# Start of the kernel: order and queues of the first weight and activation loads, and warm-up matmuls on the tensor engine

A Trainium2 kernel in raw Bass, reviewed for correctness before it was run.

## The reference

~~~python
import numpy as np
import jax
import jax.numpy as jnp
def _softmax(x, axis=-1):
    return jax.nn.softmax(x, axis=axis)
def _gelu(x):
    return jax.nn.gelu(x, approximate=True)
def _silu(x):
    return jax.nn.silu(x)
def _sigmoid(x):
    return jax.nn.sigmoid(x)
def _layernorm(x, axis=-1, eps=1e-05):
    m = jnp.mean(x, axis=axis, keepdims=True)
    v = jnp.var(x, axis=axis, keepdims=True)
    return (x - m) / jnp.sqrt(v + eps)
def _scatter_add(tgt, idx, src, axis=0):
    return tgt.at[idx].add(src)
def _segment_sum(src, seg, n):
    return jax.ops.segment_sum(src, seg, n)
kernel_name = 'mk_decoder_postln_d1_seqx_r4_cb35d7'
def setup_inputs(seed: int=0):
    np.random.seed(seed)
    _w = jnp.asarray
    def _rec_inputs():
        import jax
        import jax.numpy as jnp
        _rk = jax.random.key(seed)
        x = -9.806e-05 + 1 * jax.random.normal(jax.random.fold_in(_rk, 1), (4, 1024, 256), jnp.float32)
        _lenS = 1024 - jax.random.randint(jax.random.fold_in(_rk, 7), (4,), 0, max(1, 1024 // 4) + 1, jnp.int32)
        _lenS2 = 64 - jax.random.randint(jax.random.fold_in(_rk, 8), (4,), 0, max(1, 64 // 4) + 1, jnp.int32)
        _ctx_1024P = jax.random.normal(jax.random.fold_in(_rk, 11), (4, 16, 256), jnp.float32)
        _ctx_1024c = jax.random.dirichlet(jax.random.fold_in(_rk, 511), 0.3 * jnp.ones((16,), jnp.float32), (4, 64))
        _ctx_1024t = jnp.einsum('bsk,bkd->bsd', _ctx_1024c, _ctx_1024P)
        _ctx_1024t = _ctx_1024t * jax.lax.rsqrt(jnp.mean(jnp.square(_ctx_1024t)) + 1e-12) * 0.953939
        ctx_1024 = -1.52775e-05 + 0.999936 * (_ctx_1024t + 0.3 * jax.random.normal(jax.random.fold_in(_rk, 611), (4, 64, 256), jnp.float32))
        return (x, ctx_1024)
    x, ctx_1024 = _rec_inputs()
    def _L0_attn_setup():
        import jax, jax.numpy as jnp
        import numpy as np
        LN_EPS = 1e-05
        def _forward(x, W_in, conv_w, conv_b, a_param, W_out, ln_w, ln_b):
            B, T, D = x.shape
            K = conv_w.shape[-1]
            proj = jnp.einsum('btd,ed->bte', x, W_in)
            gate, val = (proj[..., :D], proj[..., D:])
            g = jax.nn.sigmoid(gate)
            v = jax.lax.conv_general_dilated(val.transpose(0, 2, 1), conv_w, window_strides=(1,), padding=[(K // 2, K // 2)], feature_group_count=D, dimension_numbers=('NCH', 'OIH', 'NCH'))
            v = (v + conv_b[None, :, None]).transpose(0, 2, 1)
            a = jnp.tanh(a_param)
            gv = g * v
            def step(h, u):
                h = a * h + u
                return (h, h)
            h0 = jnp.zeros((B, D), dtype=x.dtype)
            _, y = jax.lax.scan(step, h0, gv.transpose(1, 0, 2))
            y = y.transpose(1, 0, 2)
            res = x + jnp.einsum('btd,ed->bte', y, W_out)
            mu = jnp.mean(res, axis=-1, keepdims=True)
            var = jnp.mean(jnp.square(res - mu), axis=-1, keepdims=True)
            return (res - mu) * jax.lax.rsqrt(var + LN_EPS) * ln_w + ln_b
        key = jax.random.key(seed)
        ks = jax.random.split(key, 6)
        B, T, D, K = (8, 512, 256, 5)
        x = jax.random.normal(ks[0], (B, T, D), dtype=jnp.float32)
        W_in = jax.random.normal(ks[1], (2 * D, D), dtype=jnp.float32) * (1.0 / np.sqrt(D))
        conv_w = jax.random.normal(ks[2], (D, 1, K), dtype=jnp.float32) * (1.0 / np.sqrt(K))
        conv_b = jax.random.normal(ks[3], (D,), dtype=jnp.float32) * 0.1
        a_param = jax.random.normal(ks[4], (D,), dtype=jnp.float32)
        W_out = jax.random.normal(ks[5], (D, D), dtype=jnp.float32) * (1.0 / np.sqrt(D))
        ln_w = jnp.ones((D,), dtype=jnp.float32)
        ln_b = jnp.zeros((D,), dtype=jnp.float32)
        return {'x': x, 'W_in': W_in, 'conv_w': conv_w, 'conv_b': conv_b, 'a_param': a_param, 'W_out': W_out, 'ln_w': ln_w, 'ln_b': ln_b}
    _L0_attn_all = _L0_attn_setup()
    _L0_attn_in = {k: v for k, v in _L0_attn_all.items() if k in ('W_in', 'conv_w', 'conv_b', 'a_param', 'W_out', 'ln_w', 'ln_b')}
    del _L0_attn_all
    def _L0_xattn_setup():
        import jax, jax.numpy as jnp
        import numpy as np
        D = 256
        NUM_ITERS = 3
        EPS = 1e-06
        SCALE = D ** (-0.5)
        def rmsnorm(x, w, eps=EPS):
            return x * jax.lax.rsqrt(jnp.mean(x * x, axis=-1, keepdims=True) + eps) * w
        def gru_cell(x, h, wih, whh, bih, bhh):
            gx = x @ wih.T + bih
            gh = h @ whh.T + bhh
            xr, xz, xn = jnp.split(gx, 3, axis=-1)
            hr, hz, hn = jnp.split(gh, 3, axis=-1)
            r = jax.nn.sigmoid(xr + hr)
            z = jax.nn.sigmoid(xz + hz)
            n = jnp.tanh(xn + r * hn)
            return (1.0 - z) * n + z * h
        key = jax.random.key(seed)
        ks = jax.random.split(key, 8)
        B, K, M, d = (8, 64, 1024, D)
        w_std = d ** (-0.5)
        return {'slots': jax.random.normal(ks[0], (B, K, d), jnp.float32), 'P': jax.random.normal(ks[1], (B, M, d), jnp.float32), 'Wq': jax.random.normal(ks[2], (d, d), jnp.float32) * w_std, 'Wk': jax.random.normal(ks[3], (d, d), jnp.float32) * w_std, 'Wv': jax.random.normal(ks[4], (d, d), jnp.float32) * w_std, 'gru_wih': jax.random.normal(ks[5], (3 * d, d), jnp.float32) * w_std, 'gru_whh': jax.random.normal(ks[6], (3 * d, d), jnp.float32) * w_std, 'gru_bih': jnp.zeros((3 * d,), jnp.float32), 'gru_bhh': jnp.zeros((3 * d,), jnp.float32), 'slot_norm_w': jnp.ones((d,), jnp.float32), 'input_norm_w': jnp.ones((d,), jnp.float32)}
    _L0_xattn_all = _L0_xattn_setup()
    _L0_xattn_in = {k: v for k, v in _L0_xattn_all.items() if k in ('Wq', 'Wk', 'Wv', 'gru_wih', 'gru_whh', 'gru_bih', 'gru_bhh', 'slot_norm_w', 'input_norm_w')}
    del _L0_xattn_all
    def _L0_ffn_setup():
        import jax, jax.numpy as jnp
        import numpy as np
        B, S, H, E = (2, 2048, 256, 8)
        SCALE = 0.5
        key = jax.random.key(seed)
        k1, k2 = jax.random.split(key)
        x = jax.random.normal(k1, (B, S, H), dtype=jnp.float32)
        gate_w = jax.random.normal(k2, (E, H), dtype=jnp.float32) * 0.02
        coeff = SCALE * (1.0 + 0.05 * jnp.arange(E, dtype=jnp.float32))
        expert_w = coeff[:, None, None] * jnp.eye(H, dtype=jnp.float32)
        return {'x': x, 'gate_w': gate_w, 'expert_w': expert_w}
    _L0_ffn_all = _L0_ffn_setup()
    _L0_ffn_in = {k: v for k, v in _L0_ffn_all.items() if k in ('gate_w', 'expert_w')}
    del _L0_ffn_all
    return {'x': x, 'ctx_1024': ctx_1024, 'L0_attn_W_in': _L0_attn_in['W_in'], 'L0_attn_conv_w': _L0_attn_in['conv_w'], 'L0_attn_conv_b': _L0_attn_in['conv_b'], 'L0_attn_a_param': _L0_attn_in['a_param'], 'L0_attn_W_out': _L0_attn_in['W_out'], 'L0_attn_ln_w': _L0_attn_in['ln_w'], 'L0_attn_ln_b': _L0_attn_in['ln_b'], 'L0_xattn_Wq': _L0_xattn_in['Wq'], 'L0_xattn_Wk': _L0_xattn_in['Wk'], 'L0_xattn_Wv': _L0_xattn_in['Wv'], 'L0_xattn_gru_wih': _L0_xattn_in['gru_wih'], 'L0_xattn_gru_whh': _L0_xattn_in['gru_whh'], 'L0_xattn_gru_bih': _L0_xattn_in['gru_bih'], 'L0_xattn_gru_bhh': _L0_xattn_in['gru_bhh'], 'L0_xattn_slot_norm_w': _L0_xattn_in['slot_norm_w'], 'L0_xattn_input_norm_w': _L0_xattn_in['input_norm_w'], 'L0_ffn_gate_w': _L0_ffn_in['gate_w'], 'L0_ffn_expert_w': _L0_ffn_in['expert_w']}
def reference(x, ctx_1024, L0_attn_W_in, L0_attn_conv_w, L0_attn_conv_b, L0_attn_a_param, L0_attn_W_out, L0_attn_ln_w, L0_attn_ln_b, L0_xattn_Wq, L0_xattn_Wk, L0_xattn_Wv, L0_xattn_gru_wih, L0_xattn_gru_whh, L0_xattn_gru_bih, L0_xattn_gru_bhh, L0_xattn_slot_norm_w, L0_xattn_input_norm_w, L0_ffn_gate_w, L0_ffn_expert_w):
    import jax
    import jax.numpy as jnp
    def _L0_attn_ref(x, W_in, conv_w, conv_b, a_param, W_out, ln_w, ln_b):
        import jax, jax.numpy as jnp
        import numpy as np
        LN_EPS = 1e-05
        def _forward(x, W_in, conv_w, conv_b, a_param, W_out, ln_w, ln_b):
            B, T, D = x.shape
            K = conv_w.shape[-1]
            proj = jnp.einsum('btd,ed->bte', x, W_in)
            gate, val = (proj[..., :D], proj[..., D:])
            g = jax.nn.sigmoid(gate)
            v = jax.lax.conv_general_dilated(val.transpose(0, 2, 1), conv_w, window_strides=(1,), padding=[(K // 2, K // 2)], feature_group_count=D, dimension_numbers=('NCH', 'OIH', 'NCH'))
            v = (v + conv_b[None, :, None]).transpose(0, 2, 1)
            a = jnp.tanh(a_param)
            gv = g * v
            def step(h, u):
                h = a * h + u
                return (h, h)
            h0 = jnp.zeros((B, D), dtype=x.dtype)
            _, y = jax.lax.scan(step, h0, gv.transpose(1, 0, 2))
            y = y.transpose(1, 0, 2)
            res = x + jnp.einsum('btd,ed->bte', y, W_out)
            mu = jnp.mean(res, axis=-1, keepdims=True)
            var = jnp.mean(jnp.square(res - mu), axis=-1, keepdims=True)
            return (res - mu) * jax.lax.rsqrt(var + LN_EPS) * ln_w + ln_b
        return _forward(x, W_in, conv_w, conv_b, a_param, W_out, ln_w, ln_b)
    def _L0_xattn_ref(slots, P, Wq, Wk, Wv, gru_wih, gru_whh, gru_bih, gru_bhh, slot_norm_w, input_norm_w):
        import jax, jax.numpy as jnp
        import numpy as np
        D = 256
        NUM_ITERS = 3
        EPS = 1e-06
        SCALE = D ** (-0.5)
        def rmsnorm(x, w, eps=EPS):
            return x * jax.lax.rsqrt(jnp.mean(x * x, axis=-1, keepdims=True) + eps) * w
        def gru_cell(x, h, wih, whh, bih, bhh):
            gx = x @ wih.T + bih
            gh = h @ whh.T + bhh
            xr, xz, xn = jnp.split(gx, 3, axis=-1)
            hr, hz, hn = jnp.split(gh, 3, axis=-1)
            r = jax.nn.sigmoid(xr + hr)
            z = jax.nn.sigmoid(xz + hz)
            n = jnp.tanh(xn + r * hn)
            return (1.0 - z) * n + z * h
        Pn = rmsnorm(P, input_norm_w)
        k_proj = Pn @ Wk.T
        v_proj = Pn @ Wv.T
        for _ in range(NUM_ITERS):
            sn = rmsnorm(slots, slot_norm_w)
            q_proj = sn @ Wq.T
            scores = jnp.einsum('bkd,bmd->bkm', q_proj, k_proj) * SCALE
            attn = jax.nn.softmax(scores, axis=-2)
            attn = attn / (jnp.sum(attn, axis=-1, keepdims=True) + EPS)
            updates = jnp.einsum('bkm,bmd->bkd', attn, v_proj)
            slots = gru_cell(updates, slots, gru_wih, gru_whh, gru_bih, gru_bhh)
        return slots
    def _L0_ffn_ref(x, gate_w, expert_w):
        import jax, jax.numpy as jnp
        import numpy as np
        B, S, H, E = (2, 2048, 256, 8)
        SCALE = 0.5
        scores = jnp.einsum('bsh,eh->bse', x, gate_w)
        chosen = jnp.argmax(scores, axis=-1)
        onehot = jax.nn.one_hot(chosen, gate_w.shape[0], dtype=x.dtype)
        expert_out = jnp.einsum('bsh,efh->bsef', x, expert_w)
        return x + jnp.einsum('bsef,bse->bsf', expert_out, onehot)
    x = _layernorm(x + _L0_attn_ref(x, L0_attn_W_in, L0_attn_conv_w, L0_attn_conv_b, L0_attn_a_param, L0_attn_W_out, L0_attn_ln_w, L0_attn_ln_b), axis=-1)
    x = _layernorm(x + _L0_xattn_ref(x, ctx_1024, L0_xattn_Wq, L0_xattn_Wk, L0_xattn_Wv, L0_xattn_gru_wih, L0_xattn_gru_whh, L0_xattn_gru_bih, L0_xattn_gru_bhh, L0_xattn_slot_norm_w, L0_xattn_input_norm_w), axis=-1)
    x = _layernorm(x + _L0_ffn_ref(x, L0_ffn_gate_w, L0_ffn_expert_w), axis=-1)
    return x
_drawn_inputs = setup_inputs
def setup_inputs(seed=0):
    import zlib
    import numpy as np
    out = dict(_drawn_inputs(seed))
    spreads = {'L0_attn_ln_w': (1.0, 0.2),
     'L0_attn_ln_b': (0.0, 0.1),
     'L0_xattn_gru_bih': (0.0, 0.1),
     'L0_xattn_gru_bhh': (0.0, 0.1),
     'L0_xattn_slot_norm_w': (1.0, 0.6),
     'L0_xattn_input_norm_w': (1.0, 0.2)}
    factors = {'L0_ffn_gate_w': 8.0}
    for name, (base, spread) in spreads.items():
        noise = np.random.default_rng([zlib.crc32(name.encode()), seed]).standard_normal(out[name].shape)
        drawn = base * np.exp(spread * noise) if base else spread * noise
        out[name] = jnp.asarray(drawn.astype(out[name].dtype))
    for name, factor in factors.items():
        out[name] = (out[name] * factor).astype(out[name].dtype)
    return out
~~~

## The kernel before

This version passed the check below.

Parts that the change does not touch are left out, as marked.

~~~python
from contextlib import ExitStack
import concourse.bass as bass
from concourse import mybir
ALU = mybir.AluOpType
ACT = mybir.ActivationFunctionType
F32 = mybir.dt.float32
F32R = mybir.dt.float32r
I32 = mybir.dt.int32
AX_X = mybir.AxisListType.X
P = 128
BANK = 512
EPS_LN = 1e-5
EPS_RMS = 1e-6
EPS_ATTN = 1e-6
B = 4
ITERS = 3
RSQRT_SEED = 0x5F3759DF
PASSES = ((0, 0), (1, 0), (0, 1))
def decoder_layer(nc, x, xT, ctxT, vecs, w_inT, w_outT, wq, wkT, wvT, wihT, whhT, gateT, expertT,
                  lnw, lnb, ident_in, order_in, out, x1_dram):
    TOK, D = x.shape
    M = ctxT.shape[1] // B
    T = TOK // B
    C = D // P
    J = T // BANK
    TJ = BANK // P
    NT = T // P
    G3 = wihT.shape[1]
    E = gateT.shape[1]
    K = 5
    HALO = K // 2
    V_CB, V_A, V_SN, V_IN, V_BIH, V_BHH = K, K + 1, K + 2, K + 3, K + 4, K + 7
    NV = K + 10
    STEPS = ITERS * B
    U = J * C
    SCALE = float(D) ** -0.5
    ROW = D + 2
    REGION = P + TOK
    NS = E + 1
    CW = P + NS
    NTL = TOK // P + E - 1
    TG = 3
    NG = NTL // TG
    SKIP = 65536
    assert NTL % TG == 0
    assert C == 2 and J == 2 and TJ == 4 and 2 * M == P and vecs.shape[2] == NV
    x_v = x.rearrange("(b t p) d -> p b t d", b=B, p=P)
    x1_f = x1_dram.rearrange("(p r) d -> p (r d)", p=P).rearrange("p (c b t) -> p c b t", c=C, b=B)
    out_v = out.rearrange("(b t p) d -> p b t d", b=B, p=P)
    xT_v = xT.rearrange("(c p) (b t) -> p c b t", p=P, b=B)
    rows = nc.dram_tensor("sorted_rows", (E * REGION + P, ROW), F32, kind="Internal").ap()
    ew_dram = nc.dram_tensor("expert_plus", (D, E * D), F32, kind="Internal").ap()
    pads = rows[0:E * REGION].rearrange("(e r) d -> r e d", e=E)[0:P]
    def corners(w, c):
        return bass.AP(w.tensor, c * P * (E * D + 1), [[E * D + 1, P], [D, E]])
    def chunks(w):
        return w.rearrange("(c p) n -> p c n", p=P)
    root = ExitStack()
    with root:
        def space(stack, side=None):
            def sb(name, shape, dt=F32):
                return stack.enter_context(nc.sbuf_tensor(name, shape, dt, side=side))
            return sb
        def sem(name):
            return root.enter_context(nc.semaphore(name))
        sb = space(root)
        psum = root.enter_context(nc.psum_tensor("psum", [P, 8, BANK], F32))
# ... lines 68 to 79 left out
        ones_h = sb("ones_halves", [P, P], F32R)
        mean_f = sb("mean_f", [P, P])
        order = sb("order", [P, E])
        epsc = sb("epsc", [P, 3])
        small = sb("small", [P, 4])
        consts_in, consts_set = sem("consts_in"), sem("consts_set")
        s_hi, s_lo, sq_done, ssum_done = sem("s_hi"), sem("s_lo"), sem("sq_done"), sem("ssum_done")
        def col(c, i):
            return vec[:, c, i:i + 1]
        def rsqrt_steps(eng, link, v, y, t, eps):
            link(eng.tensor_scalar(v, v, eps, None, ALU.add))
            link(eng.tensor_scalar(t.bitcast(I32), v.bitcast(I32), 1, None, ALU.logical_shift_right))
            link(eng.tensor_scalar(y.bitcast(I32), t.bitcast(I32), -1, RSQRT_SEED, ALU.mult, ALU.add))
            for _ in range(3):
                link(eng.tensor_tensor(t, y, y, ALU.mult))
                link(eng.scalar_tensor_tensor(out=t, in0=t, scalar=-0.5, in1=v, op0=ALU.mult, op1=ALU.mult))
                link(eng.scalar_tensor_tensor(out=y, in0=t, scalar=1.5, in1=y, op0=ALU.add, op1=ALU.mult))
        RSQRT_OPS = 12
        class Chain:
            def __init__(self, eng, s, base):
                self.eng, self.s, self.n = eng, s, base
            def __call__(self, ins):
                ins.then_inc(self.s, 1)
                self.n = self.n + 1
                self.eng.wait_ge(self.s, self.n)
        v1_in, g1_in, vec_in, xh_in = sem("v1_in"), sem("g1_in"), sem("vec_in"), sem("xh_in")
        pad_set, pad_saved = sem("pad_set"), sem("pad_saved")
        x_in = [sem(f"x_in_{i}") for i in range(2)]
        xt_in = [sem(f"xt_in_{i}") for i in range(2)]
        gate_mm, val_mm, gate_ev, val_ev = sem("gate_mm"), sem("val_mm"), sem("gate_ev"), sem("val_ev")
        tap_act, conv = sem("tap_act"), sem("conv")
        gated, gated_half, scanned = sem("gated"), sem("gated_half"), sem("scanned")
        out_mm, res_done, xb_done = sem("out_mm"), sem("res_done"), sem("xb_done")
        bn1, agg1, bn2, agg2, mul_done, add_done = (
            sem("bn1"), sem("agg1"), sem("bn2"), sem("agg2"), sem("mul_done"), sem("add_done"))
        ln_act, off1, off2 = sem("ln_act"), sem("off1"), sem("off2")
        n1_done, n2_done = sem("n1_done"), sem("n2_done")
        ms_step, rr_act, rr_mm = sem("ms_step"), sem("rr_act"), sem("rr_mm")
        x1_T, x1_ev, x1_hi, x1_lo = sem("x1_T"), sem("x1_ev"), sem("x1_hi"), sem("x1_lo")
        x1_rest, x1_low = sem("x1_rest"), sem("x1_low")
        x1_saved = [sem(f"x1_saved_{i}") for i in range(2)]
        cx_in, kv_in, wq_in, w2_in, w4_in = sem("cx_in"), sem("kv_in"), sem("wq_in"), sem("w2_in"), sem("w4_in")
        ctx_sq, ctx_ms, ctx_act, ctx_n = sem("ctx_sq"), sem("ctx_ms"), sem("ctx_act"), sem("ctx_n")
        kv_scaled, neg_set = sem("kv_scaled"), sem("neg_set")
        k_mm, k_ev, v_mm, v_ev = sem("k_mm"), sem("k_ev"), sem("v_mm"), sem("v_ev")
        fold_mm, fold_ev = sem("fold_mm"), sem("fold_ev")
        vp_mm, vp_hi, vp_sub, vp_lo = sem("vp_mm"), sem("vp_hi"), sem("vp_sub"), sem("vp_lo")
        wh_hi, wh_lo = sem("wh_hi"), sem("wh_lo")
        bias_set = sem("bias_set")
        score_mm, topped, exped, inverted = sem("score_mm"), sem("topped"), sem("exped"), sem("inverted")
# ... lines 130 to 192 left out
        R_B, Z_B, HN_B, XN_B, S_B = 0, 2, 4, 5, 6
        PAIRS = ITERS * 2
        QU = 2 * U
        NB = 2 * J
        LAST = PAIRS - 1
        UL = QU * LAST
        ew = full[:, :, 0:2, :].rearrange("p c b t -> p c (b t)")
        GROUPS = ((0, NT), (NT, NT), (2 * NT, NT), (3 * NT, TJ), (3 * NT + TJ, TJ))
        NGRP = len(GROUPS)
        BANK_OF = (6, 7, 6, 7, 6, 7, 6, 7, 6, 7, 6, 6, 7, 6, 7, 6, 7, 6, 7, 7, 6, 7, 6, 7, 7, 6, 7, 6, 7, 6, 4, 5)
        BEFORE = (None, None, 0, 1, 2, 3, 4, 5, 6, 7, 8, 10, None, 11, 12, 13, 14, 15, 16, 18, None, 19, 20, 21,
                  23, None, 24, 25, 26, 27, None, None)
        DEST_BEFORE = {12: 1, 20: 3, 25: 5}
        RANK_B = (7, 6, 6, 0, 0)
        RANK_AFTER = (9, 17, 22, None, 30)
        SOON = 3
        NSOON = 5 * TG
        NE = NSOON // TG
        NLAST = NTL - NSOON
# ... lines 212 to 259 left out
        sb1 = space(p1)
        wi = sb1("w_in", [P, C, 2 * D])
        xt = sb1("x_tm", [P, NT, D])
        wo = sb1("w_out", [P, C, D])
# ... lines 264 to 300 left out
        HG = G3 // 2
        BM = B * M
        CT = C * T
        H_AT, L_AT = 2 * CT, 2 * CT
        def matrix(flat, at_col, n):
            return flat[:, at_col:at_col + C * n].rearrange("p (c n) -> p c n", c=C)
        def by_tokens(v):
            return v.rearrange("p j (t d) -> p j t d", d=D)
        xF = [matrix(early_hi, CT, T), matrix(early_hi, H_AT + CT, T)]
        cvs = [matrix(early_lo, CT, T), full[:, :, B - 1, :]]
        val = matrix(early_lo, L_AT + CT, T + 2 * HALO)
# ... lines 312 to 321 left out
        GB, VB, OB = 0, 2, 4
        TBS = (6, 7, 0, 1)
        TAPS = K - 1
        H2 = NT // 2
        WINDOWS = ((0, 1, 1, 0), (0, 2, 2, 1), (1, 2, 0, 2), (0, 1, 3, 0), (1, 2, 0, 3), (0, 1, 4, 0), (1, 2, 0, 4))
        FIRST = (0, 1, 3, 5)
        SECOND = (1, 2, 4, 6)
        def turn_bank(i):
            return TBS[i % 4] if i < 2 * H2 else TBS[i % 2]
        def value_bank(i):
            return TBS[i % 2] if i < B else VB + i % 2
        def half(h):
            return slice(h * M, (h + 1) * M)
        def cols_of(j):
            return slice(j * BANK, (j + 1) * BANK)
        def tiles(j):
            return slice(j * TJ, (j + 1) * TJ)
        with nc.Block() as block:
            @block.sync
            def _(sp):
                def load_fm(b):
                    if b > 1:
                        sp.wait_ge(val_mm, J * C * (b - 1))
                        sp.wait_ge(gate_mm, J * C * (b - 1))
                    sp.dma_start(xF[b % 2], xT_v[:, :, b]).then_inc(x_in[b % 2], 16)
                def load_tm(b):
                    if b == 2:
                        sp.wait_ge(add_done, NT)
                    if b == B - 1:
                        sp.wait_ge(val_mm, J * C * B)
                        sp.wait_ge(gate_mm, J * C * B)
                    for j in range(J):
                        sp.dma_start(xts[b][:, j], x_v[:, b, tiles(j)]).then_inc(xt_in[b % 2], 16)
                def save(b):
                    for j in range(J):
                        sp.wait_ge(x1_ev, H2 * b + H2 // J * (j + 1))
                        sp.dma_start(x1_f[:, :, b, cols_of(j)], full[:, :, b, cols_of(j)]).then_inc(x1_saved[b // 2], 16)
                sp.dma_start(wi[:, :, D:2 * D], chunks(w_inT)[:, :, D:2 * D]).then_inc(v1_in, 16)
                sp.dma_start(xF[0][:, :, cols_of(0)], xT_v[:, :, 0, cols_of(0)]).then_inc(x_in[0], 16)
                sp.dma_start(vec[:], vecs).then_inc(vec_in, 16)
                sp.dma_start(xF[0][:, :, cols_of(1)], xT_v[:, :, 0, cols_of(1)]).then_inc(xh_in, 16)
                sp.dma_start(wi[:, :, 0:D], chunks(w_inT)[:, :, 0:D]).then_inc(g1_in, 16)
                sp.dma_start(whh_r, chunks(whhT)).then_inc(w2_in, 16)
                sp.dma_start(ident[:], ident_in).then_inc(consts_in, 16)
                load_fm(1)
                sp.dma_start(wo[:], chunks(w_outT)).then_inc(consts_in, 16)
                sp.dma_start(order[:], order_in).then_inc(consts_in, 16)
                sp.dma_start(lw[:], lnw.partition_broadcast(P)).then_inc(consts_in, 16)
                sp.dma_start(lb[:], lnb.partition_broadcast(P)).then_inc(consts_in, 16)
                sp.dma_start(cx, chunks(ctxT)).then_inc(cx_in, 16)
                load_tm(0)
                sp.dma_start(wk_r, chunks(wkT)).then_inc(kv_in, 16)
                sp.dma_start(wv_r, chunks(wvT)).then_inc(kv_in, 16)
                sp.dma_start(wq_r, chunks(wq)).then_inc(wq_in, 16)
                sp.dma_start(wih_r, chunks(wihT)).then_inc(w4_in, 16)
                load_fm(2)
                load_tm(1)
                sp.wait_ge(pad_set, 3)
                wide = pad.rearrange("p (e d) -> p e d", e=1).broadcast_to([P, E, ROW])
                sp.dma_start(pads, wide).then_inc(pad_saved, 16)
                sp.dma_start(rows[E * REGION:E * REGION + P], pad).then_inc(pad_saved, 16)
                load_fm(3)
                load_tm(2)
                load_tm(3)
# ... lines 386 to 395 left out
                for c in range(C):
                    sp.dma_start(corner[:, c], corners(expertT, c), allow_slow_non_contiguous=True).then_inc(gw_in, 16)
                sp.dma_start(eyeg[:, :, P:P + E], chunks(gateT)).then_inc(gw_in, 16)
                sp.dma_start(ew_dram, expertT).then_inc(plus_out, 16)
                sp.wait_ge(plus_out, 16)
                sp.wait_ge(corner_set, 1)
                for c in range(C):
                    sp.dma_start(corners(ew_dram, c), corner[:, c], allow_slow_non_contiguous=True).then_inc(plus_out, 16)
                sp.wait_ge(ss_mm, NB * (PAIRS - 2))
                sp.wait_ge(ssum_done, NB * (PAIRS - 2))
# ... lines 406 to 410 left out
                sp.wait_ge(plus_out, 16 * (C + 1))
                sp.dma_start(ew, chunks(ew_dram)).then_inc(ew_in, 16)
                for i in range(NB + 2, 2 * NB):
                    load_x1(i)
# ... lines 415 to 419 left out
                sp.wait_ge(base_set, 1)
                places = [row_of(i) for i in range(TG)]
                for g in range(SOON):
                    sp.wait_ge(row_out[g], 16 * GROUPS[g][1])
                for i in range(NSOON):
                    if i >= 4 * TG and i % TG == 0:
                        sp.wait_ge(turn_mm, i - 3 * TG)
                        sp.wait_ge(idx_done, i // TG - 3)
                    gather(i, places[i] if i < TG else row_of(i), gat_in[i // TG % 4])
                sp.wait_ge(base_set, 2)
                places = [row_of(NSOON + i) for i in range(TG)]
                for g in range(SOON, NGRP):
                    sp.wait_ge(row_out[g], 16 * GROUPS[g][1])
                for g in range(NE, NG):
                    sp.wait_ge(turn_mm, TG * (g - 3))
                    sp.wait_ge(idx_done, g - 3)
                    for t in range(TG):
                        i = TG * g + t
                        gather(i, places[t] if g == NE else row_of(i), gat_first[t] if g == NE else gat_in[g % 4])
                for r in range(4):
                    sp.wait_ge(out_saved[r], 16 * TG * len(range(r, NG, 4)))
            @block.scalar
            def _(act):
                def values(b, c):
                    n = C * b + c
                    if b > 0:
                        act.wait_ge(conv, TAPS * (n - C + 1))
                    for j in range(J):
                        act.wait_ge(val_mm, J * n + j + 1)
                        act.activation(val[:, c, HALO + j * BANK:HALO + (j + 1) * BANK],
                                       psum[:, VB + j, :], ACT.Copy).then_inc(val_ev, 1)
                    act.wait_ge(val_ev, J * n + J)
                    if b > 1:
                        act.wait_ge(scanned, n - 2 * C + 1)
                    act.activation(cvs[b % 2][:, c, :], val[:, c, 0:T], ACT.Identity, bias=col(c, V_CB),
                                   scale=col(c, 0)).then_inc(tap_act, 1)
                    if b > 1:
                        act.wait_ge(out_mm, NT * (b - 1))
                    for j in range(J):
                        act.wait_ge(gate_mm, J * n + j + 1)
                        act.activation(gates[:, b % 2, c, cols_of(j)], psum[:, GB + j, :],
                                       ACT.Sigmoid).then_inc(gate_ev, 1)
                def window(w):
                    lo, hi, n1, n2 = WINDOWS[w]
                    if w in (1, 2, 6):
                        act.preload_act_table_set("natural_log_exp_and_others")
                    if n1 > 0:
# ... lines 467 to 502 left out
                def keys_values():
# ... lines 504 to 506 left out
                    for c in range(C):
                        act.wait_ge(v_mm, c + 1)
                        twice = psum[:, OB + c, 0:BM].rearrange("p (b h m) -> p b h m", b=B, h=1).broadcast_to(
                            [P, B, 2, M])
                        act.activation(v_sb[:, c], twice, ACT.Copy).then_inc(v_ev, 1)
# ... lines 512 to 536 left out
                def low_slots(b):
                    for q in range(H2):
# ... lines 539 to 541 left out
                        act.activation(slots[1][:, :, b, tok_cols],
                                       psum[:, turn_bank(i), :].rearrange("p (c n) -> p c n", c=C),
                                       ACT.Copy).then_inc(x1_low, 1)
                def spread_roots(f, bank):
                    act.wait_ge(rr_mm, f + 1)
                    if f > 0:
                        act.wait_ge(attn_done, f)
                    act.activation(pair_banks(inv), psum[:, bank:bank + J, :], ACT.Copy).then_inc(rstd_done, 1)
                def first_exponentials():
                    act.wait_ge(topped, 2)
# ... lines 552 to 598 left out
                new_slots(1)
                spread_roots(0, OB)
                low_slots(1)
                value_high(6)
# ... lines 603 to 682 left out
                def normalise(p):
# ... lines 684 to 688 left out
                    for t in range(tiles_of.start, tiles_of.stop):
                        i = TG * g + t
                        act.activation(og[:, i % (4 * TG), :], expert_out(i), ACT.Identity,
                                       bias=nm3[:, r, t:t + 1], scale=rs3[:, r, t:t + 1]).then_inc(out_ready, 1)
                        if g < NE and t < TG - 1 and TG * g + 6 + t < NSOON:
                            copy_turned(TG * g + 6 + t)
                act.wait_ge(bias_set, C)
# ... lines 696 to 824 left out
                    normalise(g)
                for p in range(NE, NG + 1):
                    inverse(p)
                    normalise(p)
            @block.gpsimd
            def _(pool):
                def add_bias(b):
                    for q in range(H2):
                        j, a = 2 * q // TJ, 2 * q % TJ
                        part = xts[b][:, j, a:a + 2, :]
                        pool.wait_ge(res_done, H2 * b + q + 1)
                        bias = lb[:].rearrange("p (a d) -> p a d", a=1).broadcast_to([P, 2, D])
                        pool.tensor_tensor(part, part, bias, ALU.add).then_inc(xb_done, 1)
                def gate_product(b):
                    n = C * b
                    pool.wait_ge(gate_ev, J * n + J)
                    pool.wait_ge(conv, TAPS * (n + 1))
                    pool.tensor_tensor(cvs[b % 2][:, 0, :], cvs[b % 2][:, 0, :], gates[:, b % 2, 0, :],
                                       ALU.mult).then_inc(gated_half, 1)
                def scale_context():
                    pool.wait_ge(ctx_act, 2)
                    for c in range(C):
                        pool.tensor_tensor(cx[:, c, :], cx[:, c, :], crs, ALU.mult).then_inc(ctx_n, 1)
                pool.memset(mean_f[:], 1.0 / D)
                pool.memset(val[:, :, 0:HALO], 0.0).then_inc(consts_set, 1)
                pool.memset(val[:, :, HALO + T:], 0.0).then_inc(consts_set, 1)
                pool.memset(epsc[:, 0:1], EPS_RMS).then_inc(consts_set, 1)
                pool.memset(epsc[:, 1:2], EPS_ATTN).then_inc(consts_set, 1)
                pool.memset(epsc[:, 2:3], EPS_LN).then_inc(consts_set, 1)
                pool.memset(pad[:, 0:D], 0.0).then_inc(pad_set, 1)
                pool.memset(pad[:, D:D + 1], 1.0).then_inc(pad_set, 1)
                pool.memset(pad[:, D + 1:ROW].bitcast(I32), SKIP).then_inc(pad_set, 1)
                gate_product(0)
                pool.wait_ge(consts_in, 80)
                gate_product(1)
                scale_context()
                add_bias(0)
                gate_product(2)
                add_bias(1)
                gate_product(3)
                add_bias(2)
                add_bias(3)
                def difference(k, q):
                    h, j, c = place(q)
                    u = QU * k + q
                    pool.wait_ge(n_act, u + 1)
                    if u == 1:
# ... lines 872 to 910 left out
                def f32_iota(t, pattern, base, mult):
                    pool.iota(t, pattern, base=base, channel_multiplier=mult,
                              allow_small_or_imprecise_dtypes=True).then_inc(rc_set, 1)
                def count_tables():
                    pool.wait_ge(out_mm, NT * B)
# ... lines 916 to 960 left out
                    difference(k, 1)
                    low(k - 1, 3, 1)
                    for m in range(3):
                        difference(k, 2 * m + 2)
                        if later:
                            add_squares(k, m)
                            low(k, m, 0)
                        difference(k, 2 * m + 3)
                        if later:
                            low(k, m, 1)
                        else:
                            add_x1(m)
                add_x1(3)
                difference(LAST, 0)
                difference(LAST, 1)
                difference(LAST, 2)
                for g, (t0, n) in enumerate(GROUPS):
                    for t in range(t0, t0 + n):
                        send_row(t, g)
                for i in range(NTL):
                    send_out(i)
            @block.tensor
            def _(pe):
                def project(b, lo=0, hi=C):
                    pe.wait_ge(x_in[b % 2], 16 * (b // 2 + 1))
                    for c in range(lo, hi):
                        n = C * b + c
                        for bank, done, free, at_col in ((VB, val_mm, val_ev, D + c * P), (GB, gate_mm, gate_ev, c * P)):
                            if n == 0 and bank == GB:
                                pe.wait_ge(g1_in, 16)
                            for j in range(J):
                                if n == 0 and bank == VB and j == 1:
                                    pe.wait_ge(xh_in, 16)
                                if n > 0:
                                    pe.wait_ge(free, J * (n - 1) + j + 1)
                                for k in range(C):
                                    last = pe.matmul(psum[:, bank + j, :], wi[:, k, at_col:at_col + P],
                                                     xF[b % 2][:, k, cols_of(j)], start=k == 0, stop=k == C - 1)
                                last.then_inc(done, 1)
                def output(b, lo=0, hi=NT):
                    pe.wait_ge(scanned, C * b + C)
                    if b == B - 1:
                        pe.wait_ge(rstd_done, 1)
                    for t in range(lo, hi):
                        q = t // 2
                        if t % 2 == 0 and H2 * b + q > 1:
                            pe.wait_ge(res_done, H2 * b + q - 1)
                        if b == 1 and t == 0:
                            pe.wait_ge(v_ev, C)
                        for k in range(C):
                            last = pe.matmul(psum[:, OB + q % 2, (t % 2) * D:(t % 2 + 1) * D],
                                             gates[:, b % 2, k, t * P:(t + 1) * P], wo[:, k, :],
                                             start=k == 0, stop=k == C - 1)
                        last.then_inc(out_mm, 1)
                def transposes(b, lo=0, hi=NT):
# ... lines 1016 to 1019 left out
                    for t in range(lo, hi):
                        i = H2 * b + t // 2
                        pe.wait_ge(n2_done, NT * b + t + 1)
                        if t % 2 == 0 and H2 <= i < 2 * H2:
                            pe.wait_ge(x1_low, i - 3)
                        if t % 2 == 0 and 2 * H2 <= i < 2 * H2 + 2:
                            pe.wait_ge(d_ln, 1)
                        if t % 2 == 0 and i >= 2 * H2 + 2:
                            pe.wait_ge(x1_hi, i - 1)
                        for c in range(C):
                            at_col = c * D + (t % 2) * P
                            last = pe.matmul(psum[:, turn_bank(i), at_col:at_col + P],
                                             res[:, b % 2, t, c * P:(c + 1) * P], ident[:], is_transpose=True,
                                             start=t % 2 == 0 and c == 0, stop=b > 1, skip_group_check=True)
                        last.then_inc(x1_T, 1)
                def low_parts(b):
                    for q in range(H2):
                        i = H2 * b + q
                        pe.wait_ge(x1_hi, i + 1)
                        pe.matmul(psum[:, turn_bank(i), :].rearrange("p (c n) -> p c n", c=C), neg[:],
                                  slots[0][:, :, b, 2 * q * P:2 * (q + 1) * P], start=False, stop=True,
                                  skip_group_check=True).then_inc(x1_rest, 1)
                def context_square():
                    pe.wait_ge(ctx_sq, 1)
                    for c in range(C):
                        last = pe.matmul(psum[:, TBS[1], 0:BM], mean_f[:], kT[:, c, :], start=c == 0, stop=c == C - 1)
                    last.then_inc(ctx_ms, 1)
                def keys_and_values():
                    pe.wait_ge(ctx_n, C)
                    pe.wait_ge(kv_scaled, 2 * C)
                    pe.wait_ge(res_done, H2)
                    for banks, w, done in ((TBS, wk_r, k_mm), ((OB, OB + 1), wv_r, v_mm)):
                        for c in range(C):
                            for k in range(C):
# ... lines 1054 to 1079 left out
                def value_rest(i):
                    b, h = i // 2, i % 2
                    pe.wait_ge(vp_hi, i + 1)
                    pe.matmul(psum[:, value_bank(i), 0:HG], neg[:], vp(0, b)[:, h * HG:(h + 1) * HG],
                              start=False, stop=True, skip_group_check=True).then_inc(vp_sub, 1)
                def spread(f, bank):
                    pe.wait_ge(rr_act, 4 * f + 4)
                    if f == 0:
# ... lines 1088 to 1090 left out
                    for t in range(NT):
                        for h in range(2):
                            root = rrs[:, 2 * f + h, t:t + 1].broadcast_to([P, M])
                            last = pe.matmul(psum[half(h), bank + t // TJ, t % TJ * P:(t % TJ + 1) * P], root, ident[:],
                                             start=True, stop=True)
                    last.then_inc(rr_mm, 1)
                def half_scores(f, bank):
                    for j in range(J):
                        for c in range(C):
                            for h in range(2):
                                b = seq(f, h)
                                last = pe.matmul(psum[half(h), bank + j, :], fold[:, c, b, :],
                                                 full[:, c, b, cols_of(j)], start=c == 0, stop=c == C - 1)
                        last.then_inc(score_mm, 1)
                def first_scores(f, bank):
                    pe.wait_ge(fold_ev, C)
                    pe.wait_ge(x1_ev, 2 * H2 * (f + 1))
                    pe.wait_ge(rstd_done, f + 1)
                    if f == 0:
                        pe.wait_ge(x1_low, H2 + 2)
                    half_scores(f, bank)
                def first_sums():
                    pe.wait_ge(stack_lo, 1)
                    for j in range(J):
                        for h in range(2):
                            mine = half(h)
                            last = pe.matmul(psum[mine, S_B + j, :], ones_h[mine, mine].bitcast(F32),
                                             stack_f[mine, cols_of(j)], start=True, stop=True)
                    last.then_inc(d_mm, 1)
                def first_hidden(q, gate, bank):
                    if gate == 0:
                        pe.wait_ge(x1_low, 2 * H2 - 1 + q)
                        pe.wait_ge(wh_lo, 1)
                    else:
                        pe.wait_ge(vp_lo, 2 * B - 1 + q)
                    h, j, c = place(q)
                    pairs = [(wh[w][:, i, gate * D + c * P:gate * D + (c + 1) * P], slots[d][:, i, seq(0, h), blk(j)])
                             for i in range(C) for w, d in PASSES]
                    for i, (w, d) in enumerate(pairs):
                        pe.matmul(psum[:, bank, :], w, d, start=i == 0, stop=False, skip_group_check=True)
                pe.wait_ge(v1_in, 16)
                project(0)
                project(1)
                context_square()
                pe.wait_ge(consts_in, 80)
                output(0)
                keys_and_values()
                folded()
                project(2)
                value_input(0)
                value_input(1)
                value_rest(0)
                value_rest(1)
                output(1)
                value_input(2)
                value_input(3)
                project(3, 0, 1)
                value_rest(2)
                value_rest(3)
                project(3, 1, C)
                transposes(0)
                output(2, 0, TJ)
                low_parts(0)
                output(2, TJ, NT)
# ... lines 1155 to 1158 left out
                value_rest(5)
                spread(0, OB)
                value_input(6)
                value_input(7)
# ... lines 1163 to 1174 left out
                def mean_squares(f):
                    pe.wait_ge(ssum_done, NB * (f - 1))
                    pe.wait_ge(d_ln, f)
                    for j in range(J):
                        for h in range(2):
                            pe.matmul(psum[half(h), S_B + j, :], mean_f[:, 0:M], ssb[:, J * h + j, :],
                                      start=True, stop=True).then_inc(ss_mm, 1)
                def scores(f):
                    pe.wait_ge(s_dve, QU * (f - 1))
# ... lines 1184 to 1192 left out
                def gate_mean():
                    pe.wait_ge(gw_in, 16 * (C + 1))
                    pe.wait_ge(d_ln, PAIRS)
                    for c in range(C):
                        last = pe.matmul(psum[:, S_B, 0:E], mean_f[:], eyeg[:, c, P:P + E], start=c == 0, stop=c == C - 1)
                    last.then_inc(g_mean, 1)
                def token_bank(n):
# ... lines 1200 to 1214 left out
                def token_tile(n):
# ... lines 1216 to 1224 left out
                    for c in range(C):
                        last = pe.matmul(token_part(n, c), full[:, c, b, token_cols(n, NT)], eyeg[:, c, :],
                                         start=True, stop=True)
                    last.then_inc(tile_mm, 1)
                def late_input(n):
# ... lines 1230 to 1232 left out
                    for c in range(C):
                        pe.matmul(token_part(n, c), x1b[:, i % 2, c, token_cols(n, TJ)], eyeg[:, c, :],
                                  start=c == 0, stop=False, skip_group_check=True)
                def late_slots(n):
                    b, i = n // NT, n // TJ
                    for c in range(C):
# ... lines 1239 to 1246 left out
                        last = pe.matmul(token_part(n, c), full[:, c, b, token_cols(n, NT)], eyeg[:, c, :],
                                         start=False, stop=True, skip_group_check=True)
                    last.then_inc(tile_mm, 1)
                def late_tile(n):
                    late_input(n)
                    late_slots(n)
                def ranks(g):
# ... lines 1254 to 1262 left out
                    if g in (SOON - 1, NGRP - 1):
                        pe.matmul(counts(g), ones_f[:], cum(g)[:, :, n], start=True, stop=True)
                    pe.matmul(rank_rows(g), tri[:], hot(g)[:, :, 1:1 + n], start=True, stop=False)
                    pe.matmul(rank_rows(g), ones_f[:], cum(g)[:, :, 0:n], start=False, stop=True).then_inc(rank_mm, 1)
                def unit(k, q, between=None):
                    h, j, c = place(q)
# ... lines 1269 to 1274 left out
                    def update(gate):
                        return [(vp(w, b)[:, gate * D + c * P:gate * D + (c + 1) * P],
                                 at[(2 * k + h) % 3][:, blk(j)]) for w in range(2)]
                    def run(bank, pairs, start=True, stop=True):
                        for i, (w, d) in enumerate(pairs):
                            last = pe.matmul(psum[:, bank, :], w, d, start=start and i == 0,
                                             stop=stop and i == len(pairs) - 1, skip_group_check=begun or late)
                        return last
                    if u > 1:
# ... lines 1284 to 1286 left out
                    if u == QU + U:
                        pe.wait_ge(x1_lo, 2 * H2)
                    if q == 0 and k > 1:
                        pe.wait_ge(s_hi, NB * (k - 1))
                        pe.wait_ge(s_lo, NB * (k - 1))
# ... lines 1292 to 1316 left out
                    if u > 1:
                        pe.wait_ge(z_act, u - 1)
                    if not begun and not late:
                        run(Z_B + u % 2, hidden(1), stop=False)
                    if "ZH" in between:
# ... lines 1322 to 1441 left out
            def _(dve):
# ... lines 1443 to 1466 left out
                def residual_part(b, q):
# ... lines 1468 to 1472 left out
                    dve.wait_ge(out_mm, NT * b + 2 * q + 2)
                    dve.tensor_tensor(res[:, b % 2, 2 * q:2 * q + 2, :], psum[:, OB + q % 2, :].rearrange(
                        "p (t d) -> p t d", d=D), xts[b][:, j, a:a + 2, :], ALU.add).then_inc(res_done, 1)
                    dve.wait_ge(res_done, H2 * b + q + 1)
# ... lines 1477 to 1650 left out
                def mix(k, q, between=None):
                    h, j, c = place(q)
                    u = QU * k + q
                    if k == LAST and q > 2:
                        dve.wait_ge(n_act, u + 1)
                        dve.tensor_tensor(DF(u), full[:, c, seq(k, h), blk(j)], X(u), ALU.subtract).then_inc(d_dve, 1)
# ... lines 1657 to 1661 left out
                    dve.wait_ge(z_act, u + 1)
                    if q == 0 and k < 2:
                        dve.wait_ge(x1_saved[k], 16 * NB)
                    dve.tensor_tensor(Z(u), Z(u), DF(u), ALU.mult).then_inc(e_dve, 1)
# ... lines 1666 to 1689 left out
                def settle(k, q):
                    mix(k, q)
                    if q % C == C - 1 and k + 2 < PAIRS:
                        high(k, q // C)
                def gate_centre():
# ... lines 1695 to 2022 left out
                for i in range(NSOON, NTL - 1):
# ... lines 2024 to 2026 left out
                    statistics(i)
                    if t == 0 and g > NE:
                        offset(g - 1)
                    if t == TG - 1:
# ... lines 2031 to 2040 left out
_NAMES = ['x', 'xT', 'ctxT', 'vecs', 'w_inT', 'w_outT', 'wq', 'wkT', 'wvT', 'wihT', 'whhT', 'gateT', 'expertT',
          'lnw', 'lnb', 'ident', 'order']
def kernel(x, ctx_1024, L0_attn_W_in, L0_attn_conv_w, L0_attn_conv_b, L0_attn_a_param, L0_attn_W_out, L0_attn_ln_w,
# ... lines 2044 to 2060 left out
    arrays = {
        'x': rows, 'xT': rows.T, 'ctxT': ctx_.reshape(-1, d).T, 'vecs': vecs,
        'w_inT': np.asarray(L0_attn_W_in).T, 'w_outT': np.asarray(L0_attn_W_out).T,
        'wq': np.asarray(L0_xattn_Wq), 'wkT': np.asarray(L0_xattn_Wk).T, 'wvT': np.asarray(L0_xattn_Wv).T,
        'wihT': np.asarray(L0_xattn_gru_wih).T, 'whhT': np.asarray(L0_xattn_gru_whh).T,
# ... lines 2066 to 2069 left out
        'order': np.tile(np.arange(n_exp, 0, -1, dtype=np.float32), (128, 1)),
# ... lines 2071 to 2073 left out
    for name in _NAMES:
        a = np.ascontiguousarray(arrays[name])
        maps[f"in_{name}"] = a
        args.append(nc.dram_tensor(f"in_{name}", a.shape, mybir.dt.from_np(a.dtype), kind="ExternalInput").ap())
    out = nc.dram_tensor("out_0", rows.shape, mybir.dt.float32, kind="ExternalOutput").ap()
    x1 = nc.dram_tensor("x1_scratch", rows.shape, mybir.dt.float32, kind="Internal").ap()
# ... lines 2080 to 2083 left out
~~~

## The change

The change shortens the time before the first projection. The value half of `w_in` is loaded as two column blocks, so that the first block of outputs can start after half the bytes. The first half of the first sequence moves to the scalar engine's DMA queue, so that the two queues issue in parallel. While these loads are in flight the tensor engine runs eight throwaway matmuls on `mean_f`, so that its clock has already risen when `project(0)` begins.

~~~diff
--- before.py
+++ after.py
@@ -102,8 +102,9 @@
                 ins.then_inc(self.s, 1)
                 self.n = self.n + 1
                 self.eng.wait_ge(self.s, self.n)
         v1_in, g1_in, vec_in, xh_in = sem("v1_in"), sem("g1_in"), sem("vec_in"), sem("xh_in")
+        warm_set = sem("warm_set")
         pad_set, pad_saved = sem("pad_set"), sem("pad_saved")
         x_in = [sem(f"x_in_{i}") for i in range(2)]
         xt_in = [sem(f"xt_in_{i}") for i in range(2)]
         gate_mm, val_mm, gate_ev, val_ev = sem("gate_mm"), sem("val_mm"), sem("gate_ev"), sem("val_ev")
@@ -355,12 +356,12 @@
                 def save(b):
                     for j in range(J):
                         sp.wait_ge(x1_ev, H2 * b + H2 // J * (j + 1))
                         sp.dma_start(x1_f[:, :, b, cols_of(j)], full[:, :, b, cols_of(j)]).then_inc(x1_saved[b // 2], 16)
-                sp.dma_start(wi[:, :, D:2 * D], chunks(w_inT)[:, :, D:2 * D]).then_inc(v1_in, 16)
-                sp.dma_start(xF[0][:, :, cols_of(0)], xT_v[:, :, 0, cols_of(0)]).then_inc(x_in[0], 16)
+                sp.dma_start(wi[:, :, D:D + P], chunks(w_inT)[:, :, D:D + P]).then_inc(v1_in, 16)
+                sp.dma_start(xF[0][:, :, cols_of(1)], xT_v[:, :, 0, cols_of(1)]).then_inc(xh_in, 16)
                 sp.dma_start(vec[:], vecs).then_inc(vec_in, 16)
-                sp.dma_start(xF[0][:, :, cols_of(1)], xT_v[:, :, 0, cols_of(1)]).then_inc(xh_in, 16)
+                sp.dma_start(wi[:, :, D + P:2 * D], chunks(w_inT)[:, :, D + P:2 * D]).then_inc(v1_in, 16)
                 sp.dma_start(wi[:, :, 0:D], chunks(w_inT)[:, :, 0:D]).then_inc(g1_in, 16)
                 sp.dma_start(whh_r, chunks(whhT)).then_inc(w2_in, 16)
                 sp.dma_start(ident[:], ident_in).then_inc(consts_in, 16)
                 load_fm(1)
@@ -439,8 +440,9 @@
                 for r in range(4):
                     sp.wait_ge(out_saved[r], 16 * TG * len(range(r, NG, 4)))
             @block.scalar
             def _(act):
+                act.dma_start(xF[0][:, :, cols_of(0)], xT_v[:, :, 0, cols_of(0)]).then_inc(x_in[0], 16)
                 def values(b, c):
                     n = C * b + c
                     if b > 0:
                         act.wait_ge(conv, TAPS * (n - C + 1))
@@ -844,9 +846,9 @@
                 def scale_context():
                     pool.wait_ge(ctx_act, 2)
                     for c in range(C):
                         pool.tensor_tensor(cx[:, c, :], cx[:, c, :], crs, ALU.mult).then_inc(ctx_n, 1)
-                pool.memset(mean_f[:], 1.0 / D)
+                pool.memset(mean_f[:], 1.0 / D).then_inc(warm_set, 1)
                 pool.memset(val[:, :, 0:HALO], 0.0).then_inc(consts_set, 1)
                 pool.memset(val[:, :, HALO + T:], 0.0).then_inc(consts_set, 1)
                 pool.memset(epsc[:, 0:1], EPS_RMS).then_inc(consts_set, 1)
                 pool.memset(epsc[:, 1:2], EPS_ATTN).then_inc(consts_set, 1)
@@ -980,15 +982,21 @@
                 for i in range(NTL):
                     send_out(i)
             @block.tensor
             def _(pe):
+                def warm(n):
+                    pe.wait_ge(warm_set, 1)
+                    for _ in range(n):
+                        pe.matmul(psum[:, OB, 0:P], mean_f[:], mean_f[:], start=True, stop=True)
                 def project(b, lo=0, hi=C):
                     pe.wait_ge(x_in[b % 2], 16 * (b // 2 + 1))
                     for c in range(lo, hi):
                         n = C * b + c
                         for bank, done, free, at_col in ((VB, val_mm, val_ev, D + c * P), (GB, gate_mm, gate_ev, c * P)):
                             if n == 0 and bank == GB:
                                 pe.wait_ge(g1_in, 16)
+                            if n == 1 and bank == VB:
+                                pe.wait_ge(v1_in, 32)
                             for j in range(J):
                                 if n == 0 and bank == VB and j == 1:
                                     pe.wait_ge(xh_in, 16)
                                 if n > 0:
@@ -1127,8 +1135,9 @@
                     pairs = [(wh[w][:, i, gate * D + c * P:gate * D + (c + 1) * P], slots[d][:, i, seq(0, h), blk(j)])
                              for i in range(C) for w, d in PASSES]
                     for i, (w, d) in enumerate(pairs):
                         pe.matmul(psum[:, bank, :], w, d, start=i == 0, stop=False, skip_group_check=True)
+                warm(8)
                 pe.wait_ge(v1_in, 16)
                 project(0)
                 project(1)
                 context_square()
~~~

## The check

The check is the build for the chip, then a run in the instruction-level simulator with its race detector on. The run must end, and the outputs must be finite and agree with the reference within bounds. The ways it can end:

A. it passes
B. a data race: two accesses to the same memory (SBUF, PSUM or DRAM) that nothing orders, a PSUM bank conflict among them
C. a semaphore race: a wait that different increments can meet, or an increment or clear that is not ordered with a wait and can change what the wait sees
D. deadlock or hang: instructions wait on each other for ever, whether the build finds the cycle, the simulator stops, or the run times out
E. NaN or inf turns up in an output or on the way
F. wrong values: finite, but they differ from the reference by more than the check allows
G. a read of memory that was never written or still holds another tile's data, or an access out of bounds
H. the build refuses the kernel: no space, an operand or instruction that the hardware rules do not allow, or a check of the builder such as low-precision accumulation
I. the chip stops the program with an error

## The review, before the run

**`v1_in`, the place that deserves the least trust.** Before the change, one DMA incremented it by 16 and one wait asked for 16. Now two DMAs on the sync queue increment it:
- `wi[:, :, D:D + P]` comes first.
- `wi[:, :, D + P:2 * D]` comes three DMAs later.

Nothing on `sp` stands between them. The sync engine issues the second without waiting for the first to land or for the tensor engine to consume it. Both are therefore in flight when `pe.wait_ge(v1_in, 16)` runs.

The Trainium skill ("DMA: Bandwidth & Descriptors") says a DMA's 16 is the sum of separate contributions from up to 16 DMA engines. It adds that completion is not FIFO per issuing engine, and that two DMAs in flight need a semaphore each. A value of 16 can thus be 12 from the first block and 4 from the second, or any other mix.

The first matmul of `project(0)` reads `wi[:, k, D:D + P]`, which only the first DMA writes. So the wait for 16 does not prove what its reader needs. The later `pe.wait_ge(v1_in, 32)` is sound, because 32 is the full total.

The surrounding code avoids this form wherever it is visible:
- `consts_in` takes five DMAs and is awaited at 80.
- `x1_saved[k]` is awaited at `16 * NB`, all of its DMAs.
- `plus_out` is awaited at 16 on `sp` before further DMAs on it are issued.
- The second half of the first sequence has its own `xh_in`.

A partial wait with two DMAs outstanding is new here. A detector that follows increments should report that different increments can meet the wait. The same hole could also be reported as a data race on `wi`.

**`x_in[0]`.** Its first increment now comes from the scalar queue, and the next comes from `load_fm(2)` on sync. `load_fm(2)` first waits `val_mm >= 4` and `gate_mm >= 4`. The tensor engine reaches those counts only after passing `wait_ge(x_in[0], 16)`. The two DMAs are never in flight together, so 16 and then 32 are unambiguous. The same waits order the overwrite of `xF[0]` after its reads.

**`xh_in`.** One DMA and one wait at 16 before `j == 1`. Only its position in the queue changed. Safe.

**Second column block.** `n == 1 and bank == VB` waits for 32 before `at_col = D + P`. Gate columns still wait for `g1_in` at `n == 0`. Later trips need nothing more.

**`warm_set` and `mean_f`.** One increment on the memset and one wait at 1, so there is no uninitialised read. `mean_f` is F32 and 128 by 128, which is legal for both operands.

**PSUM bank `OB` = 4.** `warm(8)` writes columns 0 to 127 with `start=True, stop=True`, so every group closes. The next visible writer is `output(0)` on the same in-order engine, again with `start` on its first matmul. Its reader waits on `out_mm`, which the warm matmuls do not increment. No collision, and no warm value survives into a result.

**Deadlock.** `warm` depends only on the first Pool instruction, and the scalar DMA waits on nothing. `v1_in` reaches 32 from DMAs that do not depend on the tensor engine. No cycle.

**Shapes and build.** Both weight slices are [128, 2, 128] on each side with contiguous 512-byte runs. The scalar queue may issue a plain load. Safe.

**Numerics.** The operands and sums of the real matmuls are unchanged.

The only route to a pass is a simulator that treats two DMAs of one queue as completing in order. The separate semaphores of the earlier version speak against that.

Chances: A 14, B 7, C 74, D 1, E 0, F 1, G 1, H 2, I 0.
Forecast: C.

## The result

The version failed with a semaphore race.

~~~text
SemaphoreRace: PE (I-2318) waits for semaphore $106 v1_in >= 16, which can be met by SP (I-52) (incremented it to 16) and also by SP (I-55) (incremented it to 32): on hardware the wait may pass after either.
~~~

## The repair

A later version passed the same check. Against the failing version:

~~~diff
--- before.py
+++ after.py
@@ -97,19 +97,19 @@
         RSQRT_OPS = 12
         class Chain:
             def __init__(self, eng, s, base):
                 self.eng, self.s, self.n = eng, s, base
             def __call__(self, ins):
                 ins.then_inc(self.s, 1)
                 self.n = self.n + 1
                 self.eng.wait_ge(self.s, self.n)
         v1_in, g1_in, vec_in, xh_in = sem("v1_in"), sem("g1_in"), sem("vec_in"), sem("xh_in")
-        warm_set = sem("warm_set")
+        warm_set, v2_in = sem("warm_set"), sem("v2_in")
         pad_set, pad_saved = sem("pad_set"), sem("pad_saved")
         x_in = [sem(f"x_in_{i}") for i in range(2)]
         xt_in = [sem(f"xt_in_{i}") for i in range(2)]
         gate_mm, val_mm, gate_ev, val_ev = sem("gate_mm"), sem("val_mm"), sem("gate_ev"), sem("val_ev")
         tap_act, conv = sem("tap_act"), sem("conv")
         gated, gated_half, scanned = sem("gated"), sem("gated_half"), sem("scanned")
         out_mm, res_done, xb_done = sem("out_mm"), sem("res_done"), sem("xb_done")
         bn1, agg1, bn2, agg2, mul_done, add_done = (
             sem("bn1"), sem("agg1"), sem("bn2"), sem("agg2"), sem("mul_done"), sem("add_done"))
@@ -354,20 +354,20 @@
                     for j in range(J):
                         sp.dma_start(xts[b][:, j], x_v[:, b, tiles(j)]).then_inc(xt_in[b % 2], 16)
                 def save(b):
                     for j in range(J):
                         sp.wait_ge(x1_ev, H2 * b + H2 // J * (j + 1))
                         sp.dma_start(x1_f[:, :, b, cols_of(j)], full[:, :, b, cols_of(j)]).then_inc(x1_saved[b // 2], 16)
                 sp.dma_start(wi[:, :, D:D + P], chunks(w_inT)[:, :, D:D + P]).then_inc(v1_in, 16)
                 sp.dma_start(xF[0][:, :, cols_of(1)], xT_v[:, :, 0, cols_of(1)]).then_inc(xh_in, 16)
                 sp.dma_start(vec[:], vecs).then_inc(vec_in, 16)
-                sp.dma_start(wi[:, :, D + P:2 * D], chunks(w_inT)[:, :, D + P:2 * D]).then_inc(v1_in, 16)
                 sp.dma_start(wi[:, :, 0:D], chunks(w_inT)[:, :, 0:D]).then_inc(g1_in, 16)
+                sp.dma_start(wi[:, :, D + P:2 * D], chunks(w_inT)[:, :, D + P:2 * D]).then_inc(v2_in, 16)
                 sp.dma_start(whh_r, chunks(whhT)).then_inc(w2_in, 16)
                 sp.dma_start(ident[:], ident_in).then_inc(consts_in, 16)
                 load_fm(1)
                 sp.dma_start(wo[:], chunks(w_outT)).then_inc(consts_in, 16)
                 sp.dma_start(order[:], order_in).then_inc(consts_in, 16)
                 sp.dma_start(lw[:], lnw.partition_broadcast(P)).then_inc(consts_in, 16)
                 sp.dma_start(lb[:], lnb.partition_broadcast(P)).then_inc(consts_in, 16)
                 sp.dma_start(cx, chunks(ctxT)).then_inc(cx_in, 16)
                 load_tm(0)
@@ -989,19 +989,19 @@
                         pe.matmul(psum[:, OB, 0:P], mean_f[:], mean_f[:], start=True, stop=True)
                 def project(b, lo=0, hi=C):
                     pe.wait_ge(x_in[b % 2], 16 * (b // 2 + 1))
                     for c in range(lo, hi):
                         n = C * b + c
                         for bank, done, free, at_col in ((VB, val_mm, val_ev, D + c * P), (GB, gate_mm, gate_ev, c * P)):
                             if n == 0 and bank == GB:
                                 pe.wait_ge(g1_in, 16)
                             if n == 1 and bank == VB:
-                                pe.wait_ge(v1_in, 32)
+                                pe.wait_ge(v2_in, 16)
                             for j in range(J):
                                 if n == 0 and bank == VB and j == 1:
                                     pe.wait_ge(xh_in, 16)
                                 if n > 0:
                                     pe.wait_ge(free, J * (n - 1) + j + 1)
                                 for k in range(C):
                                     last = pe.matmul(psum[:, bank + j, :], wi[:, k, at_col:at_col + P],
                                                      xF[b % 2][:, k, cols_of(j)], start=k == 0, stop=k == C - 1)
                                 last.then_inc(done, 1)
~~~

## Which parts matter

Each of these was run through the same check:

- only the part of the repair at lines 106 to 106 (from `warm_set = sem("warm_set")`) of the failing version: failed with a semaphore race, as before
- the repair without its part at lines 363 to 365 (from `sp.dma_start(wi[:, :, D + P:2 * D], chunks(w_inT)[:, :, D + P:2 * D]).`) of the failing version: failed with a semaphore race, as before
- the repair without its part at lines 998 to 998 (from `pe.wait_ge(v1_in, 32)`) of the failing version: deadlocked ("DeadlockException: Deadlock detected! / simulate(): machine quiescent with 13 timeline(s) still parked — deadlock: /   core 0 I-1637: parked on SemWait { wait: SyncWait { sync_type: semaphore, id: 120, ant_name: Some("gate_ev"), wait_mode: sem_ge_imm, wait_value: Some(6), wait_reg: None }, receive_overhead_ns: 8 }")

## Why

The fault is one semaphore counting two loads that are in flight together, with a wait for only part of the total. On `sp` the changed code issues

`sp.dma_start(wi[:, :, D:D + P], chunks(w_inT)[:, :, D:D + P]).then_inc(v1_in, 16)`

and, three DMAs later,

`sp.dma_start(wi[:, :, D + P:2 * D], chunks(w_inT)[:, :, D + P:2 * D]).then_inc(v1_in, 16)`.

There is no wait between them, so `v1_in` can be moving because of either one. The tensor engine runs `warm(8)` and then `pe.wait_ge(v1_in, 16)`.

The tool's message matches these lines. I-52 and I-55 on SP are three instructions apart, as the two DMAs are: `xh_in` and `vec_in` lie between them. They bring the total to 16 and then to 32. I-2318 on PE is the wait for 16, which either increment can meet.

The later `pe.wait_ge(v1_in, 32)` is not the line reported. It asks for the whole total.

The wait for 16 matters because `project(0)` reads `wi` columns from `D` to `D + P` right after it, and only the first DMA writes those. By the Trainium skill ("DMA: Bandwidth & Descriptors"), each DMA's 16 is collected from separate DMA engines. A count of 16 can therefore mix contributions of both loads.

The repair gives the second block its own semaphore, `v2_in`, and waits for it with `pe.wait_ge(v2_in, 16)` at `n == 1 and bank == VB`. Each semaphore then has one DMA, and 16 is its full total. This cures the fault: each wait now names the load its reader needs.

The runs of parts show how the lines depend on each other:

- Declaring `v2_in` alone changes nothing, since nobody uses it.
- Without the part at lines 363 to 365, the second DMA still increments `v1_in`, and the same race is reported. Nothing would increment `v2_in` in that variant either, but the run reported the race.
- Without the part at line 998, the second DMA increments `v2_in`, so `v1_in` stops at 16 and the tensor engine's wait for 32 in `project(0)` can never be met.

The deadlock in that last variant can be followed in code order. The tensor engine stops before the value matmuls of `n == 1`. It has issued gate matmuls only for `n == 0`, so the scalar engine can raise `gate_ev` to 2 at most. The printed waiter wants `gate_ev` at 6. That fits `pool.wait_ge(gate_ev, J * n + J)` in `gate_product(1)`, where `n` is 2, but the message does not name the engine. That waiter needs scalar-engine results, which need tensor-engine work behind the unmet wait.

The part at lines 363 to 365 also moves the gate load (`g1_in`) ahead of the second value block. That order matches the order of use, gate at `n == 0` before value at `n == 1`. No run separates the move from the change of semaphore, and nothing in the message depends on it.

The warm-up matmuls, `warm_set` and the scalar-queue load on `x_in[0]` remain in the version that passed, so none of them is by itself a fault that this check finds.

Waiting for `v1_in >= 32` before `project(0)` should also remove the race, at the price of waiting for both blocks (not run).

## On a chip

It could do harm on a chip: the skill page "DMA: Bandwidth & Descriptors" reports stale partitions on trn2 in a test program where two DMAs in flight shared a semaphore. Here a mixed count of 16 would let the first value matmuls read `wi` bytes that have not landed. How likely that is with two other loads queued between the blocks is not shown, and no chip run is printed.

## The review in hindsight

The forecast was right, and it put the faulty wait first. The deciding step was to list every increment of `v1_in` and then ask what holds the second one back: "Nothing on `sp` stands between them." Two `dma_start` calls do lie between, but no wait does, and that is what counts.

The review then tied the partial total to its reader: "So the wait for 16 does not prove what its reader needs." It also separated that wait from the sound one at 32, which the tool did not report.

Setting `x_in[0]` beside it was useful. That semaphore also gets 16 and then 32, but `load_fm(2)` waits on `val_mm` and `gate_mm`, which the tensor engine raises only after passing its own wait for 16. That contrast shows the fault is not two DMAs on one semaphore as such, but two in flight at a partial wait. The version that passed keeps that use of `x_in[0]`.

## What to carry to other kernels

When one load is split into pieces so that a consumer can start early, give each piece its own semaphore, or wait only for the sum of all pieces in flight. For every wait below the total, list the DMAs that can already have been issued on that semaphore. The wait is sound if later ones are held back until after it. When increments move to a new semaphore, move the matching waits too: a wait left at the old total deadlocked here.
